# A change to a kernel

A Trainium2 kernel in raw Bass. Each change is traced through the code before it is run; then its result is given, and at the end why.

## The inputs

From the reference program:

~~~python
kernel_name = 'mk_gnn_resnorm_d4_gnn_r8_1ff638'
~~~

The reference program's inputs, by name, type and shape:

~~~text
x: float32 [6250, 256]
src: int32 [100000]
dst: int32 [100000]
L0_gnn_W1: float32 [256, 256]
L0_gnn_att_src1: float32 [4, 64]
L0_gnn_att_dst1: float32 [4, 64]
L0_gnn_b1: float32 [256]
L0_gnn_W2: float32 [256, 64]
L0_gnn_att_src2: float32 [1, 64]
L0_gnn_att_dst2: float32 [1, 64]
L0_gnn_b2: float32 [64]
L0_gnn_Wf: float32 [64, 256]
L0_gnn_bf: float32 [256]
L1_gnn_W1: float32 [256, 128]
L1_gnn_a1: float32 [1, 256]
L1_gnn_W2: float32 [256, 128]
L1_gnn_a2: float32 [1, 256]
L2_gnn_Wq: float32 [256, 256]
L2_gnn_bq: float32 [256]
L2_gnn_Wk: float32 [256, 256]
L2_gnn_bk: float32 [256]
L2_gnn_Wv: float32 [256, 256]
L2_gnn_bv: float32 [256]
L2_gnn_Wo: float32 [256, 256]
L2_gnn_bo: float32 [256]
L3_gnn_W1: float32 [256, 128]
L3_gnn_b1: float32 [128]
L3_gnn_g1: float32 [128]
L3_gnn_be1: float32 [128]
L3_gnn_W2: float32 [128, 64]
L3_gnn_b2: float32 [64]
L3_gnn_g2: float32 [64]
L3_gnn_be2: float32 [64]
L3_gnn_Wfc: float32 [448, 256]
L3_gnn_bfc: float32 [256]
~~~

## The kernel

This version passes the check below. Parts that the changes do not touch are left out, as marked.

~~~python
import concourse.bass as bass
from concourse import mybir
from concourse.alu_op_type import AluOpType as ALU
from contextlib import ExitStack
F32 = mybir.dt.float32
BF16 = mybir.dt.bfloat16
F16 = mybir.dt.float16
I32 = mybir.dt.int32
I16 = mybir.dt.int16
ACT = mybir.ActivationFunctionType
AX = mybir.AxisListType
P = 128
N = 6250
E = 100000
D = 256
WIN = -(-N // P)
NW = WIN + 1
# ... lines 18 to 20 left out
NSLOT = -(-((E + WIN * (GE - 1)) // GE + 1) // 32) * 32
# ... lines 22 to 27 left out
NC = NB * 8
RB = -(-NC // P)
# ... lines 30 to 33 left out
VALID = N - LAST * P
def wait(eng, sem, count):
    if isinstance(count, int) and count <= 0:
        return
    eng.wait_ge(sem, count)
class Link:
    def __init__(self, eng, sem):
        self.eng, self.sem, self.n = eng, sem, 0
    def __call__(self, ins):
        self.n += 1
        ins.then_inc(self.sem, 1)
        self.eng.wait_ge(self.sem, self.n)
def apart(eng, sem, count, passed):
    wait(eng, sem, count)
    eng.sem_inc(passed, 1)
def bc(ap, shape):
    return ap.to_broadcast(shape)
class Memory:
# ... lines 52 to 61 left out
    def ps(self, name, shape, dt=F32):
        return self.stack.enter_context(self.nc.psum_tensor(f"{self.stage}_{name}", shape, dt))
    def sem(self, name):
        sem = self.nc.alloc_semaphore(f"{self.stage}_{name}")
        self.sems.append(sem)
        return sem
def constants(nc, m, c):
# ... lines 69 to 72 left out
    c.tri = m.sb("tri", [P, P])
# ... lines 74 to 79 left out
    s_made = m.sem("made")
    with nc.Block() as block:
        @block.gpsimd
        def _(pool):
            link = Link(pool, s_made)
            link(pool.memset(c.ident[:, :], 0.0))
            link(pool.affine_select(out=c.ident[:, :], in_=c.ident[:, :], compare_op=ALU.not_equal, fill=1.0,
                                    base=0, pattern=[[-1, P]], channel_multiplier=1))
# ... lines 88 to 91 left out
            link(pool.affine_select(out=c.tri[:, :], in_=c.ones[:, :], compare_op=ALU.is_gt, fill=0.0,
                                    base=0, pattern=[[1, P]], channel_multiplier=-1))
            link(pool.iota(c.lanei[:, :], pattern=[[1, P]], base=0, channel_multiplier=0))
            link(pool.tensor_copy(c.lane[:, :], c.lanei[:, :]))
            link(pool.iota(c.lane_pi[:, :], pattern=[[0, 1]], base=0, channel_multiplier=1))
            link(pool.tensor_copy(c.lane_p[:, :], c.lane_pi[:, :]))
            link(pool.memset(c.valid[:, :], 0.0))
            link(pool.affine_select(out=c.valid[:, 0:1], in_=c.ones[:, 0:1], compare_op=ALU.is_gt, fill=0.0,
                                    base=VALID, pattern=[[0, 1]], channel_multiplier=-1))
class Region:
    def __init__(self, tensor):
        self.views = {F32: tensor, I32: tensor.bitcast(I32), F16: tensor.bitcast(F16), BF16: tensor.bitcast(BF16), I16: tensor.bitcast(I16)}
        self.used = 0
    def take(self, *shape, dt=F32, partitions=P):
        n = 1
        for k in shape:
            n *= k
        a = 2 if dt in (F16, BF16, I16) else 1
        flat = self.views[dt][0:partitions, self.used * a:self.used * a + n]
        self.used += -(-n // a)
        if len(shape) == 1:
            return flat
        return flat.rearrange("p (a b) -> p a b", b=shape[1])
def sort_edges(nc, c, name, key_d, other_d, acc, Y, lows, codes, order, tables, scratch, kept, degree, blank, early):
    in_y, in_acc = Region(Y), Region(acc)
    low_t, window_t, code_t, other_t = (in_y.take(RB * P) for _ in range(4))
    place = in_y.take(NSLOT)
    window = in_y.take(NSLOT)
    base = in_y.take(WIN)
    high16 = in_y.take(WIN + 1, dt=BF16)[:, 0:WIN]
    low16 = in_y.take(WIN + 1, dt=BF16)[:, 0:WIN]
    lane16 = in_y.take(NSLOT, dt=F16)
    ones16 = in_y.take(P, dt=F16)
    before = in_y.take(P)
    through = in_y.take(P)
    free_y = in_y.used
    with ExitStack() as stack:
        m = Memory(nc, stack, f"raw_{name}")
        raw = [in_y.take(RB, P, dt=I32) for _ in range(2)]
        code = [in_y.take(RB, P, dt=I16) for _ in range(2)]
        low_i = in_acc.take(RB, P, dt=I32)
        window_i = in_acc.take(RB, P, dt=I32)
        low = in_acc.take(RB, P, dt=F16)
        wide = [in_acc.take(RB, P) for _ in range(4)]
        lane_i = in_acc.take(NSLOT, dt=I32)
        code_f = [x.rearrange("p b e -> p (b e)").bitcast(F16).rearrange("p (b e) -> p b e", e=P) for x in code]
        ps = [[m.ps(f"ps{q}{h}", [P, 512]) for h in range(2)] for q in range(4)]
        s_empty, s_loaded, s_low, s_code, s_wide, s_step, s_turned, s_copied, s_stored, s_made = (m.sem(x) for x in (
            "empty", "loaded", "low", "code", "wide", "step", "turned", "copied", "stored", "made"))
        with nc.Block() as block:
            @block.sync
            def _(sp):
# ... lines 144 to 151 left out
                sp.wait_ge(s_low, 1)
                sp.dma_start(lows.rearrange("(b p) e -> p b e", p=P), low).then_inc(s_stored, 16)
# ... lines 154 to 157 left out
            def _(pool):
# ... lines 159 to 161 left out
                link(pool.iota(lane_i, pattern=[[1, NSLOT]], base=0, channel_multiplier=0))
                link(pool.tensor_copy(lane16, lane_i))
                link(pool.memset(ones16, 1.0))
                link(pool.affine_select(out=before, in_=c.ones[:, :], compare_op=ALU.is_gt, fill=0.0,
                                        base=0, pattern=[[-1, P]], channel_multiplier=1))
                link(pool.affine_select(out=through, in_=c.ones[:, :], compare_op=ALU.is_ge, fill=0.0,
                                        base=0, pattern=[[1, P]], channel_multiplier=-1))
# ... lines 169 to 171 left out
            def _(dve):
                link = Link(dve, s_step)
# ... lines 174 to 176 left out
                dve.tensor_copy(low, low_i).then_inc(s_low, 1)
# ... lines 178 to 184 left out
                for q, t in enumerate((low_t, window_t, code_t, other_t)):
                    dve.wait_ge(s_turned, q * 2 + 1)
                    dve.tensor_copy(t[:, 0:512], ps[q][0][:, :]).then_inc(s_copied, 1)
            @block.scalar
            def _(act):
                for q, t in enumerate((low_t, window_t, code_t, other_t)):
                    act.wait_ge(s_turned, q * 2 + 2)
                    act.activation(t[:, 512:RB * P], ps[q][1][:, 0:RB * P - 512], ACT.Copy).then_inc(s_copied, 1)
            @block.tensor
            def _(pe):
                for q in range(4):
                    pe.wait_ge(s_wide, q + 1)
                    for h in range(2):
                        for b in range(h * 4, min(RB, h * 4 + 4)):
                            last = pe.transpose(ps[q][h][:, (b - h * 4) * P:(b - h * 4 + 1) * P], wide[q][:, b, :], c.ident[:, :])
                        last.then_inc(s_turned, 1)
    def cuts():
        return [(a, min(a + 512, NSLOT)) for a in range(0, NSLOT, 512)]
    with ExitStack() as stack:
        m = Memory(nc, stack, f"count_{name}")
        in_acc = Region(acc)
        low1 = [in_acc.take(8, P, dt=F16) for _ in range(2)]
        away = in_acc.take(8, P, dt=F16)
        window1 = [in_acc.take(8, WIN, dt=F16) for _ in range(2)]
# ... lines 209 to 213 left out
        row = in_acc.take(WIN)
        end_p = in_acc.take(1)
        end1 = in_acc.take(NSLOT, dt=F16)
        row1 = [in_acc.take(P, dt=F16) for _ in range(4)]
        column1 = [in_acc.take(NSLOT, dt=F16) for _ in range(4)]
        starts = in_acc.take(NSLOT)
        total = in_acc.take(NSLOT)
        ps_c = m.ps("ps_c", [P, 512])
        ps_e = m.ps("ps_e", [P, 512])
        ps_a = [m.ps(f"ps_a{h}", [P, 512]) for h in range(2)]
        ps_b = [m.ps(f"ps_b{h}", [P, 512]) for h in range(2)]
        s_marks, s_counted, s_count, s_sums, s_step, s_ends, s_turned, s_end, s_end1, s_windows = (m.sem(x) for x in (
            "marks", "counted", "count", "sums", "step", "ends", "turned", "end", "end1", "windows"))
        s_hot, s_started, s_starts, s_prefix, s_away, s_late = (m.sem(x) for x in ("hot", "started", "starts", "prefix", "away", "late"))
        SPLIT = 5
        with nc.Block() as block:
            @block.vector
            def _(dve):
                def marks(t, b):
                    wait(dve, s_counted, t - 1)
                    dve.tensor_tensor(window1[b], bc(lane16[:, 0:WIN].rearrange("p (k w) -> p k w", k=1), [P, 8, WIN]),
                                      bc(window_t[:, bass.ds(t * 8, 8)].rearrange("p (k w) -> p k w", w=1), [P, 8, WIN]), ALU.is_equal)
                    for k in range(SPLIT):
                        last = dve.tensor_scalar(low1[b][:, k, :], lane16[:, 0:P], low_t[:, bass.ds(t * 8 + k, 1)], None, ALU.is_equal)
                    last.then_inc(s_marks, 1)
                marks(0, 0)
                marks(1, 1)
                with dve.Fori(1, NB // 2) as i:
                    marks(i * 2, 0)
                    marks(i * 2 + 1, 1)
# ... lines 244 to 248 left out
                link = Link(dve, s_step)
# ... lines 250 to 253 left out
                dve.tensor_tensor_scan(ends, groups, bc(c.zero[:, :], [P, WIN]), 0.0, ALU.add, ALU.add).then_inc(s_ends, 1)
                dve.wait_ge(s_ends, 1)
                link(dve.tensor_tensor(base, ends, groups, ALU.subtract))
                link(dve.scalar_tensor_tensor(base, base, float(P), ps_a[0][:, 0:WIN], ALU.mult, ALU.add))
                link(dve.tensor_scalar(high16, base, 1.0, None, ALU.mult))
                link(dve.tensor_tensor(low16, base, high16, ALU.subtract))
                link(dve.tensor_scalar(column, base, 1.0 / P, -0.5 + 0.5 / P, ALU.mult, ALU.add))
                link(dve.tensor_scalar(column, column, MAGIC, -MAGIC, ALU.add, ALU.add))
                link(dve.scalar_tensor_tensor(row, column, -float(P), base, ALU.mult, ALU.add))
                for w in range(WIN):
                    wait(dve, s_started, w - 3)
                    dve.tensor_scalar(row1[w % 4], lane16[:, 0:P], row[:, w:w + 1], None, ALU.is_equal)
                    dve.tensor_scalar(column1[w % 4], lane16, column[:, w:w + 1], None, ALU.is_equal).then_inc(s_hot, 1)
                dve.wait_ge(s_turned, 1)
                dve.tensor_copy(end_p[0:WIN, :], ps_e[0:WIN, 0:1]).then_inc(s_end, 1)
                dve.wait_ge(s_end, 1)
                dve.tensor_scalar(end1[0:WIN, :], lane16[0:WIN, :], end_p[0:WIN, :], None, ALU.is_equal).then_inc(s_end1, 1)
                dve.wait_ge(s_started, WIN)
# ... lines 272 to 274 left out
                for (a0, a1), ps in zip(cuts(), ps_b):
                    link(dve.tensor_copy(total[:, a0:a1], ps[:, 0:a1 - a0]))
                link(dve.tensor_tensor_scan(window, total, bc(c.zero[:, :], [P, NSLOT]), 0.0, ALU.add, ALU.add))
                dve.sem_inc(s_end1, 1)
                dve.wait_ge(s_prefix, 1)
                for (a0, a1), ps in zip(cuts(), ps_a):
                    link(dve.scalar_tensor_tensor(place[:, a0:a1], window[:, a0:a1], -float(P), ps[:, 0:a1 - a0], ALU.mult, ALU.add))
                for (a0, a1), ps in zip(cuts(), ps_b):
                    link(dve.tensor_copy(total[:, a0:a1], ps[:, 0:a1 - a0]))
                link(dve.tensor_tensor(place, place, total, ALU.subtract))
                link(dve.tensor_tensor_scan(starts, total, bc(c.zero[:, :], [P, NSLOT]), -1.0, ALU.add, ALU.add))
                link(dve.tensor_tensor(place, place, starts, ALU.add))
            @block.scalar
            def _(act):
                def marks(t, b):
                    wait(act, s_late, t)
                    for k in range(SPLIT, 8):
                        act.activation(away[:, k, :], lane16[:, 0:P], ACT.Abs, scale=-1.0, bias=low_t[:, bass.ds(t * 8 + k, 1)]).then_inc(s_away, 1)
                    wait(act, s_counted, t - 1)
                    act.wait_ge(s_away, t * (8 - SPLIT) + (8 - SPLIT))
                    act.activation(low1[b][:, SPLIT:8, :], away[:, SPLIT:8, :], ACT.Relu, scale=-1.0, bias=1.0).then_inc(s_late, 1)
                marks(0, 0)
                marks(1, 1)
                with act.Fori(1, NB // 2) as i:
                    marks(i * 2, 0)
                    marks(i * 2 + 1, 1)
            @block.tensor
            def _(pe):
                def tally(t, b, first=False, final=False):
                    pe.wait_ge(s_marks, t + 1)
# ... lines 305 to 310 left out
                with pe.Fori(1, NB // 2 - 1) as i:
                    tally(i * 2, 0)
                    tally(i * 2 + 1, 1)
                tally(NB - 2, 0)
                tally(NB - 1, 1, final=True)
                pe.wait_ge(s_count, 1)
                pe.matmul(ps_a[0][:, 0:WIN], c.tri[:, :], count, start=True, stop=True)
                pe.matmul(ps_b[0][:, 0:WIN], c.ones[:, :], count, start=True, stop=True).then_inc(s_sums, 1)
                pe.wait_ge(s_ends, 1)
                pe.matmul(ps_e[0:WIN, 0:1], ends[0:1, :], c.ones[0:1, 0:1], start=True, stop=True).then_inc(s_turned, 1)
                for w in range(WIN):
                    pe.wait_ge(s_hot, w + 1)
                    for (a0, a1), ps in zip(cuts(), ps_a):
                        last = pe.matmul(ps[:, 0:a1 - a0], row1[w % 4], column1[w % 4][:, a0:a1], start=w == 0, stop=w == WIN - 1)
                    last.then_inc(s_started, 1)
                pe.wait_ge(s_end1, 1)
                for (a0, a1), ps in zip(cuts(), ps_b):
                    last = pe.matmul(ps[:, 0:a1 - a0], ones16[0:WIN, :], end1[0:WIN, a0:a1], start=True, stop=True)
                last.then_inc(s_windows, 1)
                pe.wait_ge(s_starts, 2)
                pe.wait_ge(s_end1, 2)
                for (a0, a1), pa, pb in zip(cuts(), ps_a, ps_b):
                    pe.matmul(pa[:, 0:a1 - a0], through, starts[:, a0:a1], start=True, stop=True)
                    last = pe.matmul(pb[:, 0:a1 - a0], c.ones[:, :], starts[:, a0:a1], start=True, stop=True)
                last.then_inc(s_prefix, 1)
    with ExitStack() as stack:
        m = Memory(nc, stack, f"rank_{name}")
        in_acc = Region(acc)
        in_y.used = free_y
        low_row = [in_y.take(8 * P, dt=F16) for _ in range(2)]
        code_row = [in_y.take(8 * P, dt=F16) for _ in range(2)]
# ... lines 342 to 352 stand in the diff
        column = [in_acc.take(8) for _ in range(2)]
        row = [in_acc.take(8) for _ in range(2)]
        row1 = [in_acc.take(8, P, dt=F16) for _ in range(2)]
        column1 = [in_acc.take(8, NSLOT, dt=F16) for _ in range(2)]
# ... lines 357 to 367 stand in the diff
        def exists(t):
            return t < NB
        in_acc_end = Region(acc)
        value16 = in_acc_end.take(NSLOT, dt=F16)
        value = in_acc_end.take(NSLOT)
        empty = in_acc_end.take(NSLOT)
        node_t = in_acc_end.take(SB, P)
        with nc.Block() as block:
            @block.sync
            def _(sp):
# ... lines 378 to 384 stand in the diff
            @block.vector
# ... lines 386 to 395 stand in the diff
                    u = t + 1
                    if now:
                        dve.wait_ge(s_prefix, t + 1)
                        dve.wait_ge(s_start, t + 1)
                        dve.tensor_tensor(base, base, ps_r[b][:, 8 * WIN:9 * WIN], ALU.add).then_inc(s_total, 1)
                        dve.tensor_tensor(picked, ps_g[b][:, 0:8 * WIN].rearrange("p (k w) -> p k w", w=WIN), window1[b], ALU.mult).then_inc(s_picked, 1)
                    if then:
                        arrived(u, n)
                        dve.tensor_scalar(turned[n], low_row[n], c.lane_p[:, :], None, ALU.is_equal).then_inc(s_turned, 1)
                    if now:
                        dve.wait_ge(s_total, t + 1)
                        dve.tensor_scalar(high16, base, 1.0, None, ALU.mult).then_inc(s_high, 1)
                        dve.wait_ge(s_picked, t + 1)
# ... lines 409 to 442 stand in the diff
                link = Link(dve, s_step)
                for (a0, a1), ps in zip(cuts(), ps_p):
                    link(dve.tensor_copy(value16[:, a0:a1], ps[:, 0:a1 - a0]))
                link(dve.tensor_copy(value, value16.bitcast(I16)))
                link(dve.tensor_scalar(empty, value, 0.0, None, ALU.is_equal))
                link(dve.memset(order.window[:, :], WIN))
                link(dve.memset(order.row[:, NSLOT:], PAD_ROW))
                link(dve.scalar_tensor_tensor(value, empty, float(PAD_ROW + CODE), value, ALU.mult, ALU.add))
                link(dve.tensor_scalar(order.row[:, 0:NSLOT], value, -float(CODE), None, ALU.add))
                link(dve.scalar_tensor_tensor(order.place[:, :], empty, 1024.0, place, ALU.mult, ALU.add))
                link(dve.tensor_copy(order.window[:, LEAD:LEAD + NSLOT], window))
                link(dve.scalar_tensor_tensor(value, window, 8192.0, order.place[:, :], ALU.mult, ALU.add))
            @block.scalar
            def _(act):
                def low_marks(u, b):
                    wait(act, s_low, u)
                    for k in range(8):
# ... lines 460 to 479 stand in the diff
                                           ALU.is_equal, ALU.mult).then_inc(s_valued, 1)
                batches(pool, step)
            @block.tensor
            def _(pe):
                def prefix(u, n):
                    pe.wait_ge(s_marks, u + 1)
                    pe.wait_ge(s_low, u + 1)
                    wait(pe, s_ahead, u - 1)
                    wait(pe, s_total, u - 1)
                    for j in range(8):
                        last = pe.matmul(ps_r[n][:, (j + 1) * WIN:9 * WIN].rearrange("p (k w) -> p k w", w=WIN), low1[n][:, j, :],
                                         bc(window1[n][:, j:j + 1, :], [P, 8 - j, WIN]), start=j == 0, stop=j == 7)
                    last.then_inc(s_prefix, 1)
                def starts(u, n):
                    pe.wait_ge(s_ahead, u + 1)
                    wait(pe, s_base, u)
                    wait(pe, s_picked, u - 1)
                    pe.wait_ge(s_turned, u + 1)
                    for k in range(8):
                        to, mine = ps_g[n][:, k * WIN:(k + 1) * WIN], turned[n][:, k * P:(k + 1) * P]
                        pe.matmul(to, mine, high16, start=True, stop=False)
                        last = pe.matmul(to, mine, low16, start=False, stop=k == 0)
# ... lines 502 to 510 stand in the diff
                    last.then_inc(s_placed, 1)
                def step(t, b):
                    late = t > 0
                    if exists(t + 1):
                        prefix(t + 1, 1 - b)
                    for k in range(4 if late else 0):
                        put(t - 1, 1 - b, k)
                    if exists(t + 1):
# ... lines 519 to 526 stand in the diff
    with ExitStack() as stack:
        m = Memory(nc, stack, f"tables_{name}")
        in_acc = Region(acc)
        in_acc.used = in_acc_end.used
        place_t = in_acc.take(SB, P, dt=F16)
        previous = in_acc.take(SB, P)
        equal = in_acc.take(SB, P)
        first = in_acc.take(SB, P)
        flag = in_acc.take(SB * 3, P, dt=BF16).rearrange("p (b q) e -> p b q e", q=3)
        heads = in_acc.take(3, 8)
        links = in_acc.take(2, 8)
        turns = in_acc.take(18)
        ps_i = [m.ps(f"ps_i{h}", [P, 512]) for h in range(2)]
        ps_p = [m.ps(f"ps_p{h}", [P, 512]) for h in range(2)]
        ps_b = [m.ps(f"ps_b{h}", [P, 512]) for h in range(2)]
        s_id, s_place, s_stored, s_read, s_row, s_equal, s_begins, s_begun, s_flags, s_turns, s_kept, s_step = (m.sem(x) for x in (
            "id", "place", "stored", "read", "row", "equal", "begins", "begun", "flags", "turns", "kept", "step"))
        full = NSLOT // P
        def by_chunk_d(d, n):
            return [(d[0:full * P].rearrange("(b p) n -> p b n", p=P), slice(0, P), slice(0, full)),
                    (d[full * P:NSLOT].rearrange("(b p) n -> p b n", b=1), slice(0, NSLOT - full * P), slice(full, SB))]
        with nc.Block() as block:
            @block.sync
            def _(sp):
                sp.wait_ge(s_id, 2)
                sp.wait_ge(s_step, 3)
                ids = scratch[P:P + NSLOT * P].rearrange("(k e) -> k e", e=P)
                for d, p, b in by_chunk_d(ids, P):
                    sp.dma_start(d, node_t[p, b, :]).then_inc(s_stored, 16)
                sp.dma_start(scratch[P - 1:P].rearrange("(p a) -> p a", a=1), c.minus_half[0:1, :]).then_inc(s_stored, 16)
                sp.wait_ge(s_stored, 48)
                for d, p, b in by_chunk_d(scratch[P - 1:P - 1 + NSLOT * P].rearrange("(k e) -> k e", e=P), P):
                    sp.dma_start(previous[p, b, :], d).then_inc(s_read, 16)
                for q, o in enumerate((P, 2 * P - 1, P - 1)):
                    sp.dma_start(heads[0:NBT, q:q + 1, :].rearrange("t a k -> t (a k)"), scratch[o // P * P:o // P * P + NSLOT * P].rearrange("(t k e) -> t k e", k=8, e=P)[:, :, o % P], allow_slow_non_contiguous=True).then_inc(s_row, 16)
# ... lines 562 to 564 left out
                for d, t in zip(kept, (order.row[:, 0:NSLOT], order.place[:, :], order.window[:, :])):
# ... lines 566 to 585 left out
            def _(dve):
                rest = NSLOT - full * P
                for t in (node_t, place_t, previous):
                    dve.memset(t[:, full:SB, :], 0.0).then_inc(s_step, 1)
                dve.wait_ge(s_step, 3)
# ... lines 591 to 595 left out
                link = Link(dve, s_step)
                link.n = 3
                def mask(q, x):
                    link(dve.tensor_tensor(first, node_t, x, ALU.is_equal))
# ... lines 600 to 602 left out
                mask(1, bc(node_t[:, :, 0:1], [P, SB, P]))
                mask(2, bc(node_t[:, :, P - 1:P], [P, SB, P]))
                dve.wait_ge(s_read, 32)
                dve.tensor_tensor(equal, node_t, previous, ALU.is_equal).then_inc(s_equal, 1)
                dve.wait_ge(s_equal, 1)
                dve.tensor_scalar(flag[:, :, 0, :], equal, HUGE, -HUGE, ALU.mult, ALU.add).then_inc(s_flags, 1)
                dve.wait_ge(s_row, 48)
                link(dve.memset(turns[:, 0:18:17], -HUGE))
                link(dve.tensor_tensor(links[0:NBT, 0, :], heads[0:NBT, 0, :], heads[0:NBT, 2, :], ALU.is_equal))
                link(dve.tensor_tensor(links[0:NBT, 1, :], heads[0:NBT, 0, :], heads[0:NBT, 1, :], ALU.is_equal))
# ... lines 613 to 619 left out
def linear(nc, c, stage, sources, weights, width, drain_v, drain_a, tables=(), table_by="", ones_row=False, ahead_v=None):
    with ExitStack() as stack:
        m = Memory(nc, stack, stage)
        K = len(sources)
        turned = m.sb("turned", [P, 2, K, P])
# ... lines 625 to 629 left out
        s_fetched, s_t, s_turned, s_product, s_v, s_a, s_passed, s_ones, s_ahead = (
            m.sem(x) for x in ("fetched", "t", "turned", "product", "v", "a", "passed", "ones", "ahead"))
        s_stored = [m.sem(f"stored{b}") for b in range(2)]
        cuts = [(a, min(a + 512, width)) for a in range(0, width, 512)]
        with nc.Block() as block:
            if ones_row:
                @block.gpsimd
                def _(pool):
                    n = sources[-1][2]
                    pool.memset(turned[n:n + 1, :, K - 1, :], 1.0).then_inc(s_ones, 1)
            @block.tensor
            def _(pe):
                def turn(w, b):
                    wait(pe, s_turned, w - 1)
                    apart(pe, s_fetched, w + 1, s_passed)
# ... lines 645 to 647 left out
                def product(w, b):
                    pe.wait_ge(s_turned, w + 1)
                    if drain_v is not None:
                        wait(pe, s_v, w - 1)
                    if drain_a is not None:
                        wait(pe, s_a, w - 1)
                    for a0, a1 in cuts:
                        for k, (x, c0, n) in enumerate(sources):
                            n += ones_row and k == K - 1
                            last = pe.matmul(ps_o[b][:, a0:a1], turned[0:n, b, k, :], weights[k][0:n, a0:a1], start=k == 0, stop=k == K - 1)
# ... lines 658 to 674 left out
            def _(act):
                def copy(w, b):
                    act.wait_ge(s_t, w + 1)
                    wait(act, s_product, w - 1)
                    for k, (x, c0, n) in enumerate(sources):
                        last = act.activation(turned[0:n, b, k, :], ps_t[b][0:n, k * P:(k + 1) * P], ACT.Copy)
                    last.then_inc(s_turned, 1)
                def drain(w, b):
# ... lines 683 to 685 left out
                    if "a" in table_by:
                        wait(act, s_stored[b], (w // 2) * (16 * len(tables)) if isinstance(w, int) else (w - b) * (8 * len(tables)))
# ... lines 688 to 702 left out
            def _(dve):
                def drain(w, b):
# ... lines 705 to 707 left out
                    if ahead_v is not None:
                        dve.wait_ge(s_ahead, w + 1)
                    if "v" in table_by:
                        wait(dve, s_stored[b], (w // 2) * (16 * len(tables)) if isinstance(w, int) else (w - b) * (8 * len(tables)))
                    drain_v(dve, ps_o[b], w, tile[:, b, :]).then_inc(s_v, 1)
                def fetch(w, b):
                    wait(dve, s_t, w - 1)
# ... lines 715 to 717 left out
                    if ahead_v is not None:
                        ahead_v(dve, w).then_inc(s_ahead, 1)
# ... lines 720 to 753 left out
        _, self.values = self.nc.values_load_multi_w_load_instructions(
            self.order.window[0:1, bass.ds(t0 * 8 + (self.first + LEAD), self.U * 8)], engines=(self.engine_type,), min_val=0, max_val=NW - 1,
            skip_runtime_bounds_check_because="a window's number is a count of windows, at most WIN")
# ... lines 757 to 760 left out
def attention_pass(nc, c, stage, order, tables, table, width, acc, Y, H, C, kind, node=None, value_c0=0, queries=None, early=None):
# ... lines 762 to 764 left out
    RING = 2 if dot else 4
# ... lines 766 to 772 left out
    with ExitStack() as stack:
        m = Memory(nc, stack, stage)
        in_y = Region(Y)
        rows = in_y.take(RING * 8, width).rearrange("p (r k) n -> p r k n", k=8)
        summand = in_y.take(16, R).rearrange("p (b k) n -> p b k n", k=8)
        index = m.sb("index", [P, RING, 8], I32)
        place_row = [m.sb(f"place_row{b}", [P, 8 * P], F16) for b in range(2)]
        turned = [m.sb(f"turned{b}", [P, 8 * P], F32 if dot else BF16) for b in range(2)]
        onehot = [m.sb(f"onehot{b}", [P, 8, P]) for b in range(2)]
        distance = m.sb("distance", [P, 8, P], F16)
# ... lines 783 to 805 left out
        s_rows = [m.sem(f"rows{g}") for g in range(RING * (4 if dot else 1))]
        s_place = [m.sem(f"place{b}") for b in range(2)]
        s_flags = [m.sem(f"flags{b}") for b in range(2)]
        (s_index, s_turned, s_onehot, s_at_node, s_spread, s_raw, s_logit, s_joined, s_product, s_query, s_weight, s_summand, s_summed, s_added,
         s_flat, s_forward, s_local, s_ends, s_row_forward, s_row_peak, s_fall, s_columns, s_fade, s_widened, s_peak, s_back, s_argument, s_own,
         s_faded, s_ready, s_early, s_distance, s_passed, s_passed_pe, s_passed_sp, s_passed_act) = (m.sem(x) for x in (
            "index", "turned", "onehot", "at_node", "spread", "raw", "logit", "joined", "product", "query", "weight", "summand", "summed", "added",
            "flat", "forward", "local", "ends", "row_forward", "row_peak", "fall", "columns", "fade", "widened", "peak", "back", "argument", "own",
            "faded", "ready", "early", "distance", "passed", "passed_pe", "passed_sp", "passed_act"))
        def lives(t):
            return not isinstance(t, int) or 0 <= t < NBT
        def fetched(eng, t, r, pair=None):
            if dot:
                eng.wait_ge(s_rows[r * 4 + pair], t * 16 + (32 - r * 16))
            else:
                eng.wait_ge(s_rows[r], t * 32 + (128 - r * 32))
        def batches(eng, step, last=NBT, windows=None):
            for t in range(last):
                if windows is not None and t % U == 0:
                    windows.load(t)
                step(t, t % U)
        with nc.Block() as block:
            @block.sync
            def _(sp):
                n_early = early(sp, s_early) if early is not None else 0
                def fetch(t, j):
                    b = j % 2
                    if not isinstance(t, int) or t > 1:
                        apart(sp, s_turned, t - 1, s_passed_sp)
                    sp.dma_start(place_row[b][:, :], tables.place[bass.ds(t * 8, 8), :].rearrange("k e -> (k e)").rearrange("(a n) -> a n", a=1).to_broadcast([P, 8 * P])).then_inc(s_place[b], 16)
                    if guarded and lives(t):
                        if not isinstance(t, int) or t > 1:
                            apart(sp, s_peak, t - 1, s_passed_sp)
                        for h in range(H):
                            sp.dma_start(flags[b][h * K9:h * K9 + 8, :], tables.flags[bass.ds(t * 8, 8), :]).then_inc(s_flags[b], 16)
                        sp.dma_start(turns[b][0:1, 0:H * SEQ].rearrange("p (h j) -> p h j", j=SEQ),
                                     bc(tables.turns[bass.ds(t, 1), :].rearrange("p (h j) -> p h j", h=1), [1, H, SEQ])).then_inc(s_flags[b], 16)
# ... lines 843 to 847 left out
            def _(pool):
# ... lines 849 to 855 left out
                def gather(t, j):
                    r = j % RING
                    apart(pool, s_index, t + 1, s_passed)
                    for k in range(8):
# ... lines 860 to 864 left out
                        ).then_inc(s_rows[r * 4 + k // 2] if dot else s_rows[r], 16)
                batches(pool, gather)
            @block.tensor
            def _(pe):
                windows = None if kind == "neg" and node is None else Windows(nc, order, mybir.EngineType.PE, 4 if dot else 8, U)
                def of_node(t, j):
                    if not lives(t):
                        return
                    pe.wait_ge(s_turned, t + 1)
                    wait(pe, s_spread, t)
# ... lines 875 to 878 left out
                def query(t, b, pair, chunk):
                    if not lives(t):
                        return
                    pe.wait_ge(s_turned, t + 1)
                    wait(pe, s_product, t * 4 + (pair - 1))
# ... lines 884 to 888 left out
                def sums(t, b, k):
# ... lines 890 to 894 left out
                    wait(pe, s_added, t * 8 + (k - 3))
# ... lines 896 to 924 left out
                def step(t, j):
# ... lines 926 to 972 left out
            def _(act):
                def weights(t, b):
                    act.wait_ge(s_argument, t + 1)
                    wait(act, s_summed, t * 8 - 8)
                    out = summand[:, b, :, :].rearrange("p k (h n) -> p h k n", h=H)
                    act.activation(out[:, :, :, C], argument[b][:, 0, :, :], ACT.Exp, scale=1.0 if guarded else -1.0).then_inc(s_weight, 1)
                    if gat:
                        act.activation(out[:, :, :, C + 1], argument[b][:, 1, :, :], ACT.Exp).then_inc(s_weight, 1)
                def mark(t, b):
                    if lives(t):
                        wait(act, s_onehot, t)
                        for k in range(8):
                            act.activation(distance[:, k, :], c.lane[:, :], ACT.Abs, scale=-1.0, bias=order.place[:, t * 8 + k:t * 8 + k + 1]).then_inc(s_distance, 1)
                        act.wait_ge(s_distance, t * 8 + 8)
                        wait(act, s_summed, t * 8 - 8)
                        act.activation(onehot[b][:, :, :], distance[:, :, :], ACT.Relu, scale=-1.0, bias=1.0).then_inc(s_onehot, 1)
                def fading(t, b):
                    act.wait_ge(s_columns, t + 1)
                    wait(act, s_faded, t - 1)
                    act.activation(fade[b][:, :], ps_l[:, 256:256 + H], ACT.Exp).then_inc(s_fade, 1)
                def step(t, j):
# ... lines 994 to 1000 left out
            def _(dve):
                windows = Windows(nc, order, mybir.EngineType.DVE, -12, U)
                def stage_index(t, r):
                    if lives(t):
                        dve.tensor_copy(index[:, r, :], order.row[:, bass.ds(t * 8, 8)]).then_inc(s_index, 1)
                def turn(t, b):
                    if lives(t):
                        dve.wait_ge(s_place[b], t * 8 + (16 - b * 8))
                        wait(dve, s_query if dot else s_at_node, t * 4 - 4 if dot else t - 1)
                        dve.tensor_scalar(turned[b][:, :], place_row[b][:, :], c.lane_p[:, :], None, ALU.is_equal).then_inc(s_turned, 1)
                def weigh(t, b, r, pair):
                    if not lives(t):
                        return
                    if pair == 0:
                        dve.wait_ge(s_weight, (t + 1) * NARG)
                        wait(dve, s_summed, t * 8 - 8)
                    ks = slice(pair * 2, pair * 2 + 2)
                    out = summand[:, b, ks, :].rearrange("p k (h n) -> p k h n", h=H)
                    dve.tensor_tensor(out[:, :, :, 0:C], rows[:, r, ks, value_c0:value_c0 + HC].rearrange("p k (h n) -> p k h n", h=H),
                                      bc(out[:, :, :, C:C + 1], [P, 2, H, C]), ALU.mult).then_inc(s_summand, 1)
                def add(t, k, chunk, j):
# ... lines 1022 to 1025 left out
                    if k == 0:
                        dve.wait_ge(s_faded, t + 1) if guarded else wait(dve, s_added, t * 8)
# ... lines 1028 to 1030 left out
                def fade_first(t, b, chunk, j):
# ... lines 1032 to 1035 left out
                    wait(dve, s_added, t * 8)
                    dve.tensor_tensor(part, part, bc(fade[b][:, :].rearrange("p (h n) -> p h n", n=1), [P, H, CW]), ALU.mult).then_inc(s_faded, 1)
# ... lines 1038 to 1041 left out
                def meet(t, b, r):
                    if lives(t):
# ... lines 1044 to 1046 left out
                        if gat:
                            dve.tensor_tensor(argument[b][:, 1, :, :], spread[b][:, :, H:2 * H].rearrange("p k h -> p h k"),
                                              bc(order.begins[:, bass.ds(t * 8, 8)].rearrange("p (h k) -> p h k", h=1), [P, H, 8]), ALU.add).then_inc(s_own, 1)
# ... lines 1050 to 1099 left out
                def subtract(t, b):
# ... lines 1101 to 1106 left out
                    else:
                        dve.wait_ge(s_own, t + 1)
                        dve.tensor_tensor(argument[b][:, :, :, :], argument[b][:, :, :, :], bc(highest.rearrange("p (a h) k -> p a h k", a=1), [P, 2, H, 8]), ALU.subtract).then_inc(s_argument, 1)
                def step(t, j):
# ... lines 1111 to 1178 left out
def sum_pass(nc, c, stage, order, table, width, acc):
    RING = 4
    with ExitStack() as stack:
# ... lines 1182 to 1187 left out
        s_rows = [[m.sem(f"rows{r}_{h}") for h in range(2)] for r in range(RING)]
        s_index, s_onehot, s_summed, s_added, s_distance, s_passed = (m.sem(x) for x in ("index", "onehot", "summed", "added", "distance", "passed"))
        def lives(t):
            return not isinstance(t, int) or 0 <= t < NBT
        def batches(eng, step, last=NBT, windows=None):
# ... lines 1193 to 1196 left out
        with nc.Block() as block:
            @block.gpsimd
            def _(pool):
                def gather(t, r):
                    apart(pool, s_index, t + 1, s_passed)
                    for k in range(8):
# ... lines 1203 to 1207 left out
                        ).then_inc(s_rows[r][k // 4], 16)
                batches(pool, gather)
            @block.tensor
            def _(pe):
                def step(t, r):
                    b = r % 2
                    pe.wait_ge(s_onehot, t + 1)
                    for k in range(8):
                        if k % 4 == 0:
                            pe.wait_ge(s_rows[r][k // 4], t * 16 + (64 - r * 16))
                        wait(pe, s_added, t * 8 + (k - 7))
# ... lines 1219 to 1221 left out
            def _(act):
                def mark(t, b):
                    if lives(t):
                        wait(act, s_onehot, t)
                        for k in range(8):
                            act.activation(distance[:, k, :], c.lane[:, :], ACT.Abs, scale=-1.0, bias=order.place[:, t * 8 + k:t * 8 + k + 1]).then_inc(s_distance, 1)
                        act.wait_ge(s_distance, t * 8 + 8)
                        wait(act, s_summed, t * 8 - 8)
                        act.activation(onehot[b][:, :, :], distance[:, :, :], ACT.Relu, scale=-1.0, bias=1.0).then_inc(s_onehot, 1)
# ... lines 1231 to 1233 left out
            def _(dve):
                windows = Windows(nc, order, mybir.EngineType.DVE, -8, RING)
                def stage_index(t, r):
                    if lives(t):
                        dve.tensor_copy(index[:, r, :], order.row[:, bass.ds(t * 8, 8)]).then_inc(s_index, 1)
                def step(t, r):
                    for k in range(8):
                        if lives(t - 1):
                            mine = acc[:, bass.ds(windows.at(r, k - 8) * width, width)]
                            dve.wait_ge(s_summed, t * 8 + (k - 7))
                            wait(dve, s_added, t * 8 + (k - 8))
# ... lines 1245 to 1273 left out
def on_vector(nc, c, stage, loads, work, root=None, squares=None, behind=()):
    with ExitStack() as stack:
        m = Memory(nc, stack, stage)
        s_loaded, s_step, s_ask, s_root = (m.sem(x) for x in ("loaded", "step", "ask", "root"))
        s_centred, s_squared, s_behind = m.sem("centred"), m.sem("squared"), m.sem("behind")
# ... lines 1279 to 1312 left out
def row(v):
# ... lines 1314 to 1325 left out
def gnn_kernel(nc, x, src, dst,
# ... lines 1327 to 1331 left out
    with ExitStack() as stack:
# ... lines 1333 to 1336 left out
        order.row = m.sb("row", [P, NSLOT + 32], I32)
# ... lines 1338 to 1343 left out
        def move_order(name, load):
            s_moved = m.sem(f"moved_{name}_{load}")
# ... lines 1346 to 1354 left out
        Y = m.sb("Y", [P, NW * D])
        nodes = m.sb("nodes", [P, NW, 8])
        both = m.sb("both", [P, NW, 8])
# ... lines 1358 to 1372 left out
        s_early, s_lone = m.sem("early"), m.sem("lone")
        def load_x(sp, sem):
            sp.dma_start(x3[:, 0:LAST, :], x[0:LAST * P, :].rearrange("(w p) n -> p w n", p=P)).then_inc(sem, 16)
            sp.dma_start(X[0:VALID, LAST * D:(LAST + 1) * D], x[LAST * P:N, :]).then_inc(sem, 16)
# ... lines 1377 to 1417 left out
        def with_own(H):
            def work(link, dve):
                own = both[:, :, H:2 * H]
# ... lines 1421 to 1435 left out
        with ExitStack() as st:
# ... lines 1437 to 1440 left out
            bias = mm.sb("bias", [P, 256])
# ... lines 1442 to 1464 left out
        with ExitStack() as st:
            mm = Memory(nc, st, "af")
            W = mm.sb("W", [P, 256])
            bias = mm.sb("bias", [P, 64])
# ... lines 1469 to 1498 left out
        with ExitStack() as st:
            mm = Memory(nc, st, "t")
            W = mm.sb("W", [P, 2, 768])
            bias = mm.sb("bias", [P, 768])
            unused = mm.sb("unused", [P, 2])
            def work(link, dve):
# ... lines 1505 to 1511 left out
                low = acc[:, 0:NW * D].rearrange("p (w n) -> p w n", n=D)
# ... lines 1513 to 1518 left out
            s_exp = mm.sem("exp")
# ... lines 1520 to 1523 left out
            def work(link, dve):
                low = acc[:, 0:NW * D].rearrange("p (w n) -> p w n", n=D)
# ... lines 1526 to 1529 left out
            s_parked = mm.sem("parked")
# ... lines 1531 to 1541 left out
        with ExitStack() as st:
            mm = Memory(nc, st, "to")
            W = mm.sb("W", [P, 2, 256])
            bias = mm.sb("bias", [P, 256])
# ... lines 1546 to 1568 left out
        def batch_norm(tag, n, to, b, gamma, beta):
            with ExitStack() as st:
# ... lines 1571 to 1574 left out
                scale = mm.sb("scale", [P, n])
                ps = mm.ps("ps", [P, 2, 512])
                s_loaded, s_step, s_part, s_sum, s_ask, s_root = (mm.sem(x) for x in ("loaded", "step", "part", "sum", "ask", "root"))
# ... lines 1578 to 1582 left out
                with nc.Block() as block:
# ... lines 1584 to 1588 left out
                    def _(pool):
                        pool.wait_ge(s_ask, 1)
                        inverse_root(pool, c.minus_half[:, :], scale[:, :]).then_inc(s_root, 1)
# ... lines 1592 to 1597 left out
                    def _(dve):
# ... lines 1599 to 1611 left out
                        dve.tensor_scalar(scale[:, :], ps[:, 1, 0:n], 1.0 / N, EPS, ALU.mult, ALU.add).then_inc(s_ask, 1)
# ... lines 1613 to 1643 left out
        s_out = m.sem("out")
# ... lines 1645 to 1669 left out
~~~

## The check

Each version is built for the chip and then run in the instruction-level simulator with its race detector on. The run must end, and the outputs must be finite and agree with the reference within bounds. A version can fail by a data race, a semaphore race, a deadlock, NaN or inf, wrong values, a read of memory that it has not written, or a refusal by the build. The simulator fills memory that was never written with NaN and refuses most reads of bytes that still belong to an earlier tile.

## Change 1, to the kernel above

~~~diff
--- before.py
+++ after.py
@@ -342,11 +342,12 @@
         turned = [in_y.take(8 * P, dt=F16) for _ in range(2)]
         low1 = [in_y.take(8, P, dt=F16) for _ in range(2)]
         away = in_y.take(8, P, dt=F16)
+        unlike = [in_y.take(8, P, dt=F16) for _ in range(2)]
+        spaced_t = in_acc.take(RB * P)
         window1 = [in_acc.take(8, WIN, dt=F16) for _ in range(2)]
         ahead = [in_acc.take(8, WIN, dt=F16) for _ in range(2)]
         picked = in_acc.take(8, WIN)
-        same = in_acc.take(8, P, dt=F16)
-        earlier = [in_acc.take(8) for _ in range(2)]
+        same = [in_acc.take(8, P, dt=F16) for _ in range(2)]
         start = in_acc.take(8)
         slot = in_acc.take(8)
         scaled = in_acc.take(8)
@@ -357,11 +358,14 @@
         ps_r = [m.ps(f"ps_r{b}", [P, 512]) for b in range(2)]
         ps_g = [m.ps(f"ps_g{b}", [P, 512]) for b in range(2)]
         ps_p = [m.ps(f"ps_p{h}", [P, 512]) for h in range(2)]
+        ps_e = [m.ps(f"ps_e{b}", [P, 512]) for b in range(2)]
         s_rows = [m.sem(f"rows{b}") for b in range(2)]
-        s_turned, s_earlier, s_marks, s_prefix, s_ahead, s_total, s_high, s_base, s_start, s_picked, s_started, s_slot, s_scaled, s_column, s_row, s_hot, s_placed = (
-            m.sem(x) for x in ("turned", "earlier", "marks", "prefix", "ahead", "total", "high", "base", "start", "picked", "started", "slot",
+        s_turned, s_earlier, s_same, s_marks, s_prefix, s_ahead, s_total, s_high, s_base, s_start, s_picked, s_started, s_slot, s_scaled, s_column, s_row, s_hot, s_placed = (
+            m.sem(x) for x in ("turned", "earlier", "same", "marks", "prefix", "ahead", "total", "high", "base", "start", "picked", "started", "slot",
                                "scaled", "column", "row", "hot", "placed"))
-        s_step, s_passed, s_away, s_low, s_valued, s_passed_pool = (m.sem(x) for x in ("step", "passed", "away", "low", "valued", "passed_pool"))
+        s_step, s_passed, s_away, s_low, s_valued, s_passed_pool, s_spaced, s_unlike, s_own = (
+            m.sem(x) for x in ("step", "passed", "away", "low", "valued", "passed_pool", "spaced", "unlike", "own"))
+        BY_POOL = 6
         def batches(eng, step):
             for t in range(NB):
                 step(t, t % 2)
@@ -378,7 +382,7 @@
                 def fetch(t, b):
                     if t > 1:
                         apart(sp, s_turned, t - 1, s_passed)
-                        apart(sp, s_earlier, t * 8 - 8, s_passed)
+                        apart(sp, s_unlike, t * 8 - 8, s_passed)
                     for to, frm in ((low_row[b], lows), (code_row[b], codes)):
                         sp.dma_start(to, frm[bass.ds(t * 8, 8), :].rearrange("k e -> (k e)").rearrange("(a n) -> a n", a=1).to_broadcast([P, 8 * P])).then_inc(s_rows[b], 16)
                 batches(sp, fetch)
@@ -386,10 +390,6 @@
             def _(dve):
                 def arrived(t, b):
                     dve.wait_ge(s_rows[b], t * 16 + (32 - 16 * b))
-                def earlier_in_chunk(t, b, k0, k1):
-                    for k in range(k0, k1):
-                        dve.scalar_tensor_tensor(same[:, k, :], code_row[b][:, k * P:(k + 1) * P], code_t[:, t * 8 + k:t * 8 + k + 1], before,
-                                                 ALU.is_equal, ALU.mult, accum_out=earlier[b][:, k:k + 1]).then_inc(s_earlier, 1)
                 def step(t, b):
                     n = 1 - b
                     now, then = t >= 0, exists(t + 1)
@@ -409,34 +409,35 @@
                         dve.tensor_reduce(start, picked, AX.X, ALU.add).then_inc(s_started, 1)
                         dve.wait_ge(s_high, t + 1)
                         dve.tensor_tensor(low16, base, high16, ALU.subtract).then_inc(s_base, 1)
+                        dve.wait_ge(s_started, t + 1)
+                        dve.wait_ge(s_earlier, t + 1)
+                        dve.tensor_tensor(slot, start, ps_e[b][:, 0:8], ALU.add).then_inc(s_slot, 1)
                     if then:
                         dve.tensor_tensor(window1[n], bc(lane16[:, 0:WIN].rearrange("p (k w) -> p k w", k=1), [P, 8, WIN]),
                                           bc(window_t[:, u * 8:u * 8 + 8].rearrange("p (k w) -> p k w", w=1), [P, 8, WIN]), ALU.is_equal).then_inc(s_marks, 1)
                     if now:
-                        dve.wait_ge(s_started, t + 1)
-                        dve.wait_ge(s_earlier, (t + 1) * 8)
-                        dve.tensor_tensor(slot, start, earlier[b], ALU.add).then_inc(s_slot, 1)
-                    if then:
-                        earlier_in_chunk(u, n, 0, 2)
-                    if now:
                         dve.wait_ge(s_slot, t + 1)
                         dve.tensor_scalar(scaled, slot, 1.0 / P, -0.5 + 0.5 / P, ALU.mult, ALU.add).then_inc(s_scaled, 1)
                     if then:
-                        earlier_in_chunk(u, n, 2, 4)
+                        dve.wait_ge(s_unlike, u * 8 + 8)
+                        wait(dve, s_earlier, u - 1)
+                        dve.scalar_tensor_tensor(same[n], unlike[n], 0.0, bc(c.tri[:, :].rearrange("p (k e) -> p k e", k=1), [P, 8, P]),
+                                                 ALU.is_equal, ALU.mult).then_inc(s_same, 1)
                     if now:
                         dve.wait_ge(s_scaled, t + 1)
                         dve.tensor_scalar(column[b], scaled, MAGIC, -MAGIC, ALU.add, ALU.add).then_inc(s_column, 1)
-                    if then:
-                        earlier_in_chunk(u, n, 4, 6)
-                    if now:
                         dve.wait_ge(s_column, t + 1)
-                        wait(dve, s_valued, t * 8 - 8)
+                        wait(dve, s_valued, t * BY_POOL - BY_POOL)
                         dve.scalar_tensor_tensor(row[b], column[b], -float(P), slot, ALU.mult, ALU.add).then_inc(s_row, 1)
                         for k in range(8):
                             wait(dve, s_placed, t * 8 + (k - 15))
                             dve.tensor_scalar(column1[b][:, k, :], lane16, column[b][:, k:k + 1], None, ALU.is_equal).then_inc(s_hot, 1)
-                    if then:
-                        earlier_in_chunk(u, n, 6, 8)
+                            if k == 0:
+                                dve.wait_ge(s_row, t + 1)
+                            if k >= BY_POOL:
+                                dve.tensor_scalar(row1[b][:, k, :], lane16[:, 0:P], row[b][:, k:k + 1], other_t[:, t * 8 + k:t * 8 + k + 1],
+                                                  ALU.is_equal, ALU.mult).then_inc(s_own, 1)
+                dve.tensor_scalar(spaced_t, code_t, 1024.0, None, ALU.mult).then_inc(s_spaced, 1)
                 step(-1, 1)
                 batches(dve, step)
                 dve.wait_ge(s_placed, NC)
@@ -460,20 +461,30 @@
                         act.activation(away[:, k, :], lane16[:, 0:P], ACT.Abs, scale=-1.0, bias=low_t[:, u * 8 + k:u * 8 + k + 1]).then_inc(s_away, 1)
                     act.wait_ge(s_away, u * 8 + 8)
                     act.activation(low1[b], away, ACT.Relu, scale=-1.0, bias=1.0).then_inc(s_low, 1)
+                def compare(u, b):
+                    act.wait_ge(s_rows[b], u * 16 + (32 - 16 * b))
+                    wait(act, s_same, u - 1)
+                    for k in range(8):
+                        act.activation(unlike[b][:, k, :], code_row[b][:, k * P:(k + 1) * P], ACT.Abs, scale=-1024.0,
+                                       bias=spaced_t[:, u * 8 + k:u * 8 + k + 1]).then_inc(s_unlike, 1)
                 def step(t, b):
                     act.wait_ge(s_prefix, t + 1)
                     wait(act, s_start, t - 1)
                     act.activation(ahead[b].rearrange("p k w -> p (k w)")[:, WIN:8 * WIN], ps_r[b][:, WIN:8 * WIN], ACT.Copy).then_inc(s_ahead, 1)
+                    if exists(t + 1):
+                        compare(t + 1, 1 - b)
                     if exists(t + 2):
                         low_marks(t + 2, b)
                 low_marks(0, 0)
+                act.wait_ge(s_spaced, 1)
+                compare(0, 0)
                 low_marks(1, 1)
                 batches(act, step)
             @block.gpsimd
             def _(pool):
                 def step(t, b):
                     apart(pool, s_row, t + 1, s_passed_pool)
-                    for k in range(8):
+                    for k in range(BY_POOL):
                         if t * 8 + (k - 15) > 0:
                             apart(pool, s_placed, t * 8 + (k - 15), s_passed_pool)
                         pool.tensor_scalar(row1[b][:, k, :], lane16[:, 0:P], row[b][:, k:k + 1], other_t[:, t * 8 + k:t * 8 + k + 1],
@@ -502,9 +513,18 @@
                         if k > 0:
                             last = pe.matmul(to, mine, ahead[n][:, k, :], start=False, stop=True)
                     last.then_inc(s_start, 1)
+                def earlier(u, n):
+                    pe.wait_ge(s_same, u + 1)
+                    wait(pe, s_slot, u - 1)
+                    for k in range(8):
+                        last = pe.matmul(ps_e[n][:, k:k + 1], same[n][:, k, :], ones16[:, 0:1], start=True, stop=True)
+                    last.then_inc(s_earlier, 1)
                 def put(t, b, k):
                     pe.wait_ge(s_hot, t * 8 + (k + 1))
-                    pe.wait_ge(s_valued, t * 8 + (k + 1))
+                    if k < BY_POOL:
+                        pe.wait_ge(s_valued, t * BY_POOL + (k + 1))
+                    else:
+                        pe.wait_ge(s_own, t * (8 - BY_POOL) + (k - BY_POOL + 1))
                     first, final = t == 0 and k == 0, t == NB - 1 and k == 7
                     for (a0, a1), ps in zip(cuts(), ps_p):
                         last = pe.matmul(ps[:, 0:a1 - a0], row1[b][:, k, :], column1[b][:, k, a0:a1], start=first, stop=final)
@@ -519,8 +539,11 @@
                         starts(t + 1, 1 - b)
                     for k in range(4 if late else 8, 8):
                         put(t - 1, 1 - b, k)
+                    if exists(t + 1):
+                        earlier(t + 1, 1 - b)
                 prefix(0, 0)
                 starts(0, 0)
+                earlier(0, 0)
                 batches(pe, step)
                 for k in range(8):
                     put(NB - 1, 1, k)
~~~

### Trace

1. Hunks in order.
- Buffers: `unlike` (two, F16) in Y; `spaced_t` at the head of acc; `same` becomes two; `earlier` goes.
- PSUM and semaphores: adds `ps_e0/1`, `s_same`, `s_spaced`, `s_unlike`, `s_own`, and `BY_POOL = 6`.
- Sync: `fetch` waits on `s_unlike` instead of `s_earlier`.
- Vector: `earlier_in_chunk` goes. `slot` moves ahead of `window1` and reads `ps_e[b]`. Adds `same[n]`, `spaced_t`, and row1 for k = 6, 7.
- Scalar: adds `compare`. Pool: six rows rather than eight.
- PE: adds `earlier`; `put` chooses between `s_valued` and `s_own`.

2. Space in Y. N = 6250 gives WIN = 49 and NW = 50, so Y holds 12800 words. 100000 edges in chunks of 128 are 782 chunks; in an even number of batches of 8 that suggests NB = 98 and RB = 7. `cuts()` fills only two banks, so NSLOT is at most 1024. Even at 1024 the fixed part is 3584 + 2048 + 49 + 50 + 512 + 64 + 256 = 6563 words. Then low_row, code_row, turned and low1 take 4096, away 512 and unlike 1024: 12195, under 12800. With NSLOT 832 it is 11715. The margin at 1024 is 2420 bytes, and it does not overflow.

3. Space in acc. spaced_t 896, window1, ahead and picked 1176, same 1024, small tiles 56, row1 1024, column1 at most 8192: 12368 words. `acc[:, 0:NW * D]` shows at least 12800. It fits.

4. PSUM. ps_r, ps_g, ps_p and ps_e have two banks each: eight in all, which is exactly the memory. The count stage's `ps_e` has another stage prefix and its stack has closed.

5. Is the mask turned the right way? Before: `before[p,e]` is 1 for e < p, summed over e. Now `same[p,k,m]` is (code_row[m] equals code_t[p]) times `tri[p,m]`. The `tri` select has pattern `[[1, P]]` and multiplier -1, compared `is_gt`, so it is 1 for m > p. The matmul is lhsT.T @ ones, hence output m is the sum over p < m of equal codes. That is the same count, at most 127, on the same partition. Using `before` would have been wrong; `tri` is right.

6. Can `unlike` round a difference to zero? The codes are int16 bits viewed as fp16, and neighbouring small values differ by no less than 2^-24. Times 1024 this is 2^-14, the smallest normal fp16. `spaced_t` is fp32 and a product by 1024 is exact; the Trainium skill's ScalarE page gives one fused fp32 multiply-add for scale and bias, so equal codes give exactly 0. The codes are values below 1, so no overflow after the factor. The lines that build the codes, and any sentinel for padding, are left out; even a large difference compares unequal to 0.

7. Operands. Scalar reads F16 SBUF, bias [P,1] fp32, writes F16 SBUF. Vector takes F16 and fp32 SBUF inputs, both starting at partition 0. `slot` has one PSUM input. The matmul has F16 on both sides; `ones16` lies below `free_y`, written in the raw stage. `code_t` columns 0 to 895 are all written by the two copies per q. Vector's new row1 has two fp32 pointer scalars, so the shared-dtype rule holds.

8. Eight `start=True` matmuls in one bank: does k = 1 destroy column 0? The flag clears bits, not data, and each column is a single closed group. Column 0 keeps its value, and `last.then_inc(s_earlier, 1)` follows the eighth; matmuls complete in order.

9. Start-up, for deadlock. Vector writes `spaced_t`, then step(-1): turned[0], window1[0], waits `s_unlike` 8. Scalar: low_marks(0), `s_spaced` 1, rows[0] at 32, compare(0) brings 8. Vector emits `s_same` 1. PE: prefix(0), starts(0) with `s_ahead` 1. Scalar reaches step(0) after low_marks(1), needs only `s_prefix` 1. Then earlier(0) with `s_same` 1. Vector step(0): base, turned[1], `s_base` 1, then `s_earlier` 1 is there, slot, window1[1] brings `s_marks` 2. PE prefix(1) sits behind earlier(0) and needs that 2. No cycle: earlier(0) needs nothing from step(0).

10. Middle, t = 10. Vector step 10 needs `s_earlier` 11: earlier(10), at the end of PE step 9, wants `s_same` 11 (Vector step 9) and `s_slot` 9. Before it come put(8,4..7), wanting `s_hot`, `s_valued` at most 54 and `s_own` 18, all from step 8. starts(10) wants `s_base` 10, from step 9 before slot(9). slot(9) wants earlier(9), which PE issued before prefix(10). Vector's same(11) wants `s_unlike` 96, from Scalar step 10, which wants `s_prefix` 11 only and rows of fetch(11). fetch(11) wants `s_turned` 10 and `s_unlike` 80, both old. It moves.

11. Last: at t = 97, `then` and `exists(98)` are false, so no same, compare or earlier is asked for. put(97,7) waits `s_own` 97*2 + 2 = 196 = 98*2; put(97,5) waits `s_valued` 588 = 98*6. Totals agree.

12. Reuse of buffers.
- unlike[b]: compare(u) waits `s_same` u-1, which covers same(u-2).
- same[n]: waits `s_earlier` u-1, covering earlier(u-2).
- ps_e[n]: `s_slot` u-1 covers slot(u-2); concurrent halves lie in other banks.
- code_row: fetch(t) waits t*8-8, the end of compare(t-2). low_row stays with `s_turned`.
- row[b]: Pool's reads of t-2 end at (t-2)*6+6 = t*6-6, the count waited. Vector's own two reads are covered by its wait on its own later increment, `dve.wait_ge(s_column, t + 1)`, ahead of the overwrite, and put(t-3) onwards does not touch them.
- row1 k = 6, 7: `s_placed` t*8+(k-15) is just put(t-2,k).

13. Does Vector read `row` stale? `dve.wait_ge(s_row, t + 1)` at k = 0 precedes the k = 6 read. `slot` is overwritten at t+1 after that wait; `start` after `s_slot`.

14. Semaphore race on `s_rows`, now waited by two engines? The next increments on rows[b] need both `s_turned` and the eighth `s_unlike`, each after its engine's wait, so neither threshold can be met by a later fetch. Each other new semaphore has one incrementing engine.

15. Moved `slot` and window1: window1[n] was last read by prefix(t-1) and picked(t-1), covered by `s_prefix` t+1 and `s_picked` t+1 above. The end tiles over `spaced_t` and `same` are written after `s_placed` NC, behind the last compare and earlier by the same chain.

16. Weighing. No fault emerged. The riskiest new access is Scalar's read of `code_row` against the next fetch, closed by `apart(sp, s_unlike, t * 8 - 8, s_passed)`. Remaining doubt: the unseen code encoding and semaphore budget. The forecast is a pass.

Verdict before the run: it passes the check (chance of passing: 86 in 100).

### Result

The version passed the check. It also gave the right result on a Trainium2 chip.

## Why change 1 passed

A near version failed with a data race:

~~~text
PsumBankConflict: PSUM bank conflict (core 0): DVE READ(rank_src_ps_g0) and the earlier PE WRITE(rank_src_ps_g0) both use PSUM bank 2, partitions 0-31, and nothing orders them: the earlier instruction is PE instruction #958 and engine DVE is only synchronized with PE instructions through #950.
Prior Instruction I-10217 :  PE Matmult out=[dt.float32@rank_src_ps_g0_set+399:[[512, 128], [1, 1]]] in=[dt.float16@all_Y_set+11526:[[25600, 128], [1, 1]], dt.float16@all_acc_set+5040:[[26400, 128], [1, 128]]] start_tensor_calc=True stop_tensor_calc=True tile_size=(128, 128) tile_position=(0, 0)  update:S[rank_src_earlier]++1
[cut]
~~~

From that version to this one:

~~~diff
--- before.py
+++ after.py
@@ -359,4 +359,5 @@
         ps_g = [m.ps(f"ps_g{b}", [P, 512]) for b in range(2)]
         ps_p = [m.ps(f"ps_p{h}", [P, 512]) for h in range(2)]
+        ps_e = [m.ps(f"ps_e{b}", [P, 512]) for b in range(2)]
         s_rows = [m.sem(f"rows{b}") for b in range(2)]
         s_turned, s_earlier, s_same, s_marks, s_prefix, s_ahead, s_total, s_high, s_base, s_start, s_picked, s_started, s_slot, s_scaled, s_column, s_row, s_hot, s_placed = (
@@ -411,5 +412,5 @@
                         dve.wait_ge(s_started, t + 1)
                         dve.wait_ge(s_earlier, t + 1)
-                        dve.tensor_tensor(slot, start, ps_g[b][:, 8 * WIN:8 * WIN + 8], ALU.add).then_inc(s_slot, 1)
+                        dve.tensor_tensor(slot, start, ps_e[b][:, 0:8], ALU.add).then_inc(s_slot, 1)
                     if then:
                         dve.tensor_tensor(window1[n], bc(lane16[:, 0:WIN].rearrange("p (k w) -> p k w", k=1), [P, 8, WIN]),
@@ -517,5 +518,5 @@
                     wait(pe, s_slot, u - 1)
                     for k in range(8):
-                        last = pe.matmul(ps_g[n][:, 8 * WIN + k:8 * WIN + k + 1], same[n][:, k, :], ones16[:, 0:1], start=True, stop=True)
+                        last = pe.matmul(ps_e[n][:, k:k + 1], same[n][:, k, :], ones16[:, 0:1], start=True, stop=True)
                     last.then_inc(s_earlier, 1)
                 def put(t, b, k):
~~~

The easiest place to break was where PE puts the new per-batch count. `earlier(t)` follows `starts(t)` on PE. `starts` ends with `last.then_inc(s_start, 1)`, and that lets Vector read `ps_g[b][:, 0:8 * WIN]` into `picked`. Nothing holds `earlier` back until that read ends: it waits only for `s_same` and for the `s_slot` of two batches before.

The near version wrote the count to `ps_g[n][:, 8 * WIN + k:8 * WIN + k + 1]`. The columns are separate but the bank is the same. Its message shows PE's write at column 399, which is 8*49 + 7, so k = 7, raising `rank_src_earlier`. Vector is synchronized only through #950, eight instructions before #958; that fits the end of `starts`, followed by eight `earlier` matmuls. The reading instruction is not printed; `picked` is the likely one.

The passing version's line is `ps_e = [m.ps(f"ps_e{b}", [P, 512]) for b in range(2)]`. The count gets its own bank, its only Vector reader waits for `dve.wait_ge(s_earlier, t + 1)`, and rewriting waits for `wait(pe, s_slot, u - 1)`.

The rule is in the message and in the Trainium skill's PSUM page: order two engines by bank and quadrant, not by address. That page measured matching collisions on trn2. The near version on a chip: not run.

The trace in hindsight. The forecast was right. Steps 4 and 12 decided it: eight banks fit, and "concurrent halves lie in other banks". They never weigh the count against the `picked` read, the risk the near run exposed.

Step 10 is false in "wants `s_prefix` 11 only and rows of fetch(11)": Scalar step 10 also waits for `s_start` 9 and, in `compare(11)`, for `s_same` 10. Both come from earlier batches, so no cycle follows.

Steps 2 and 3 rested on left-out constants. The message bears them out: offset 11526 puts `ones16` at word 5763, giving NSLOT 832, and 5040 is `same[0]` at k = 7 with RB 7. Step 6 rested on the unseen code encoding; the pass and the chip run settle that for these inputs, and the semaphore budget too.

To carry over. When a change adds a PE result beside one that another engine drains, check whether the two share a PSUM bank and whether the new write is ordered after that drain; separate columns do not help.
